# A change to a kernel

A Trainium2 kernel in raw Bass. Each change is traced through the code before it is run; then its result is given, and at the end why.

## The inputs

The reference program's inputs, by name, type and shape:

~~~text
x: float32 [4, 512, 256]
ctx_1024: float32 [4, 1601, 256]
mask_SxS2_ik0: int32 [512, 1601]
g_xattn: float32 [1]
g_ffn: float32 [1]
L0_xattn_Wq: float32 [256, 256]
L0_xattn_bq: float32 [256]
L0_xattn_Wk: float32 [256, 256]
L0_xattn_bk: float32 [256]
L0_xattn_Wv: float32 [256, 256]
L0_xattn_bv: float32 [256]
L0_xattn_Wo: float32 [256, 256]
L0_xattn_bo: float32 [256]
L0_ffn_W1: float32 [1024, 256]
L0_ffn_b1: float32 [1024]
L0_ffn_W2: float32 [256, 1024]
L0_ffn_b2: float32 [256]
~~~

## The kernel

This version passes the check below. Parts that the changes do not touch are left out, as marked.

~~~python
from contextlib import ExitStack
import concourse.bass as bass
from concourse import mybir
F32 = mybir.dt.float32
F32R = mybir.dt.float32r
BF16 = mybir.dt.bfloat16
I32 = mybir.dt.int32
ALU = mybir.AluOpType
ACT = mybir.ActivationFunctionType
AX = mybir.AxisListType
P = 128
BATCH, TOK, D = 4, 512, 256
KEYS = 1601
FF = 1024
TT = TOK // P
DC = D // P
# ... lines 17 to 19 left out
FT = FF // P
NCH = 4
CW = -(-KEYS2 // NCH)
CW += CW % 2
CSTART = [0] + [KEYS2 - (NCH - 1 - c) * (CW - 2) - (CW - 2) for c in range(1, NCH)]
CEND = CSTART[1:] + [KEYS2]
NS = TT * NCH
AHEAD = 6
HALF = 2 * 4 * P
EPS = 1e-5
SCALE = 0.25
MASKED = -float(2.0 ** 127)
# ... lines 32 to 40 stand in the diff
        u = [f"T{n - AHEAD}"]
        if first:
            u += EXTRA_S.get(n, [])
        if n == NS - 2 and not last:
            u.append("X0")
        if n == NS - 1 and not last:
            u.append("X1")
        plan["score"][n] = u
    plan["drain"] = (["T10", "T11", "T12", "T13"] if last
                     else ["T10", "Q0", "T11", "Q1", "T12", "T13"])
    for k in range(KT):
# ... lines 52 to 56 left out
        if 4 <= k < 12 and not last:
            u.append(f"C{k - 4}")
        if first:
            u += EXTRA_K.get(k, [])
        plan["key"][k] = u
    order = sum((plan["score"][n] for n in range(AHEAD, NS)), []) + plan["drain"]
# ... lines 63 to 69 left out
def by_act(name):
    return name == "Wvo" or name[0] not in NO_ACT
class Batch:
    def __init__(self, b):
        self.b = b
        self.first = isinstance(b, int) and b == 0
        self.last = isinstance(b, int) and b == BATCH - 1
        self.plan, self.order = ((FIRST_PLAN, FIRST) if self.first else
                                 (LAST_PLAN, LAST) if self.last else (MID_PLAN, MID))
    def base(self, order_len, first_len, pro_len):
        if self.first:
            return pro_len
        return (self.b - 1) * order_len + (pro_len + first_len)
    def use(self, name):
        return self.base(len(MID), len(FIRST), len(PRO)) + self.order.index(name)
    def bank(self, name):
        at = 0 if self.first else len(FIRST)
        return (len(PRO) + at + self.order.index(name)) % EB
    def hi(self, name):
        n = [sum(map(by_act, o)) for o in (MID, FIRST, PRO)]
        return self.base(*n) + sum(map(by_act, self.order[:self.order.index(name)]))
assert len(MID) % EB == 0 and NS % SB == 0
def pro_hi(name):
    return sum(map(by_act, PRO[:PRO.index(name)]))
# ... lines 94 to 97 left out
def build(nc, x, ctx_in, mask, g_x, g_f, Wq, bq, Wk, bk, Wv, bv, Wo, bo, W1, b1, W2, b2, out):
    with ExitStack() as stack:
        def sb(name, shape, dt):
            return stack.enter_context(nc.sbuf_tensor(name, shape, dt))
        def sem(name):
            return stack.enter_context(nc.semaphore(name))
# ... lines 104 to 113 left out
        pt_hi, _ = region("pt_hi", [P, KT, TOK], F32R)
        pt_lo, _ = region("pt_lo", [P, KT, TOK], F32R)
        c_hi, c_at = region("c_hi", [P, KT, D], F32R)
        c_lo, _ = region("c_lo", [P, KT, D], F32R)
        cT_hi, _ = region("cT_hi", [P, DC, KEYS2], F32R)
        cT_lo, _ = region("cT_lo", [P, DC, KEYS2], F32R)
        raw, _ = region("raw", [P, KT, D], F32)
        probs, _ = region("probs", [P, 2, KEYS], F32)
        mbias, _ = region("mbias", [P, TT, KEYS], BF16)
        qT_hi, _ = region("qT_hi", [P, DC, TOK], F32R)
        qT_lo, _ = region("qT_lo", [P, DC, TOK], F32R)
        xT_hi, _ = region("xT_hi", [P, DC, TOK], F32R)
        xT_lo, _ = region("xT_lo", [P, DC, TOK], F32R)
        xl, _ = region("xl", [P, TT, D], F32)
        xr, _ = region("xr", [P, TT, D], F32)
        hid, hid_at = region("hid", [P, 2, TOK], F32)
        xn2, _ = region("xn2", [P, TT, D], F32)
        w1T, w1T_at = region("w1T", [P, DC, FF], F32R)
        w2T, w2T_at = region("w2T", [P, FT, D], F32R)
        m_hi, _ = region("m_hi", [P, DC, D], F32R)
        m_lo, _ = region("m_lo", [P, DC, D], F32R)
        vo_hi, _ = region("vo_hi", [P, DC, D], F32R)
        vo_lo, _ = region("vo_lo", [P, DC, D], F32R)
        junk, _ = region("junk", [P, 2, D], BF16)
        U, _ = region("U", [P, D], F32)
        tb1, _ = region("tb1", [P, D], F32)
        tb2, _ = region("tb2", [P, D], F32)
        ident, _ = region("ident", [P, P], F32)
        tmp, _ = region("tmp", [P, 2 * TOK], F32)
        bqc, _ = region("bqc", [P, DC], F32)
        bkc, _ = region("bkc", [P, DC], F32)
        bvc, _ = region("bvc", [P, DC], F32)
        b1c, _ = region("b1c", [P, FT], F32)
        uc, _ = region("uc", [P, 3], F32)
        tg, _ = region("tg", [P, 2], F32)
        graw, _ = region("graw", [P, 2], F32)
        cmax, _ = region("cmax", [P, NCH], F32)
        nmax, _ = region("nmax", [P, TT], F32)
        sums, _ = region("sums", [P, TT, 2], F32)
        tot, _ = region("tot", [P, TT], F32)
        rec, _ = region("rec", [P, TT], F32)
        gain, _ = region("gain", [P, TT], F32)
        r_next, _ = region("r_next", [P, TT], F32)
        r_now, _ = region("r_now", [P, TT], F32)
        stats, _ = region("stats", [P, TT, 6], F32)
        mv, _ = region("mv", [P, TT, 2], F32)
        var, _ = region("var", [P, TT], F32)
        nhalf, _ = region("nhalf", [P, TT], F32)
        rs, _ = region("rs", [P, TT], F32)
        rt, _ = region("rt", [P, TT], F32)
        wsum, _ = region("wsum", [P, 1], F32)
        thr, _ = region("thr", [P, 2], F32)
        gate, _ = region("gate", [P, NS + 5], F32)
        pgate, _ = region("pgate", [P, 2], F32)
        ones, ones_at = region("ones", [P, P], F32)
        assert place[0] <= nc.sbuf_usable_end, place[0]
        mask_i = alias("mask_i", [P, TT, KEYS], I32, c_at)
        wraw = alias("wraw", [P, 4, DC, D], F32, w2T_at)
        wT = alias("wT", [P, 3, DC, D], F32, w1T_at)
        rep = alias("rep", [P, 2, DC, P], F32, w1T_at + 3 * DC * D * 4)
        w1raw = alias("w1raw", [P, FT, D], F32, hid_at)
        w2raw = alias("w2raw", [P, DC, FF], F32, hid_at)
        s_ps = [stack.enter_context(nc.psum_tensor(f"s_ps{i}", [P, 512], F32)) for i in range(SB)]
        e_ps = [stack.enter_context(nc.psum_tensor(f"e_ps{i}", [P, 512], F32)) for i in range(EB)]
        acc = [stack.enter_context(nc.psum_tensor(f"acc{i}", [P, 512], F32)) for i in range(2)]
        e_full, e_hi, e_free = sem("e_full"), sem("e_hi"), sem("e_free")
        s_full, s_biased, s_masked = sem("s_full"), sem("s_biased"), sem("s_masked")
        max_ready, exp_done = sem("max_ready"), sem("exp_done")
        pv_full, attn_hi, attn_split = sem("pv_full"), sem("attn_hi"), sem("attn_split")
        y_full, y_taken = sem("y_full"), sem("y_taken")
        xn_ready, xn2_ready, r_ready = sem("xn_ready"), sem("xn2_ready"), sem("r_ready")
        xl_loaded, xr_loaded, raw_loaded = sem("xl_loaded"), sem("xr_loaded"), sem("raw_loaded")
# ... lines 186 to 191 stand in the diff
        const_ready, ident_zero = sem("const_ready"), sem("ident_zero")
        tern_minus, tern_sum, tern = sem("tern_minus"), sem("tern_sum"), sem("tern")
        h_hi = sem("h_hi")
        wsum_ready, rep_ready = sem("wsum_ready"), sem("rep_ready")
        out_stored = sem("out_stored")
        xv = x.rearrange("b (t p) d -> b p t d", p=P)
        ov = out.rearrange("b (t p) d -> b p t d", p=P)
# ... lines 199 to 204 left out
        def weight_half(h):
            if h < 2:
                return w1raw[:, 4 * h:4 * h + 4, :], tmp[:].rearrange("p (f d) -> p f d", d=D)
            return (w2raw[:, :, (h - 2) * 512:(h - 1) * 512],
                    tmp[:].rearrange("p (c f) -> p c f", c=DC))
        block = stack.enter_context(nc.Block())
        @block.sync
        def _(sp):
            def load_x(dst, b, done):
                sp.dma_start(dst[:], of(xv, b, "b p t d -> (b p) t d")).then_inc(done, 16)
            def load_context(b):
                sp.dma_start(raw[:, 0:KT - 1, :],
# ... lines 217 to 234 stand in the diff
                at = Batch(b)
# ... lines 236 to 242 stand in the diff
                if not at.first:
# ... lines 244 to 250 stand in the diff
                    sp.wait_ge(c_split, b + 1)
                    if at.first:
                        sp.wait_ge(e_full, len(PRO))
                    load_context(b + 1)
                for h in range(2):
                    sp.wait_ge(y_taken, b * TT + 2 * h + 2)
                    sp.dma_start(of(ov, b, "b p t d -> (b p) t d")[:, 2 * h:2 * h + 2, :],
                                 xr[:, 2 * h:2 * h + 2, :]).then_inc(out_stored, 16)
            batch(0)
            with sp.Fori(1, BATCH - 1) as b:
                batch(b)
            batch(BATCH - 1)
# ... lines 263 to 275 stand in the diff
            nc.gpsimd.memset(f32(cT_hi[:, :, KEYS:KEYS2]), 0.0).then_inc(const_ready, 1)
            nc.gpsimd.memset(f32(cT_lo[:, :, KEYS:KEYS2]), 0.0).then_inc(const_ready, 1)
            pool.wait_ge(ident_zero, 1)
            nc.gpsimd.affine_select(out=ident[:], in_=ident[:], compare_op=ALU.not_equal, fill=1.0,
                                    base=0, pattern=[[-1, P]],
                                    channel_multiplier=1).then_inc(const_ready, 1)
            pool.wait_ge(const_ready, 5)
# ... lines 283 to 289 stand in the diff
                for dst, a, z in ((P, 0, KT - 1), (KREM, KT - 1, KT)):
                    ins = nc.gpsimd.tensor_copy(c_hi[0:dst, a:z, :], raw[0:dst, a:z, :])
                ins.then_inc(pool_step, 1)
                pool.wait_ge(pool_step, b + 1)
                for dst, a, z in ((P, 0, KT - 1), (KREM, KT - 1, KT)):
                    ins = nc.gpsimd.tensor_tensor(c_lo[0:dst, a:z, :], raw[0:dst, a:z, :],
                                                  f32(c_hi[0:dst, a:z, :]), ALU.subtract)
                ins.then_inc(c_split, 1)
            def ternarise(half):
                w, t = weight_half(half)
# ... lines 300 to 306 stand in the diff
                    split_context(b)
                pool.wait_ge(e_free, Batch(0).use("bvo") + 1)
                pool.wait_ge(xr_loaded, 16 * b + 16)
                for t in range(TT):
                    ins = nc.gpsimd.tensor_tensor(xr[:, t, :], xr[:, t, :], tb1[:], ALU.add)
                ins.then_inc(xb_ready, 1)
                if at.first:
                    for half in range(4):
                        ternarise(half)
                pool.wait_ge(xn2_ready, b + 1)
# ... lines 317 to 322 stand in the diff
                batch(b)
            batch(BATCH - 1)
        @block.tensor
        def _(pe):
            def begin(count, name, bank):
                if isinstance(count, int) and count < EB:
                    return e_ps[bank]
                pe.wait_ge(e_free, count + (1 - EB))
# ... lines 331 to 333 left out
            def split_product(ps, parts, start, stop):
                for i, (l, r) in enumerate(parts):
                    ins = nc.tensor.matmul(ps, l, r, start=start and i == 0,
                                           stop=stop and i == len(parts) - 1)
                return ins
            def scores(b, n):
                t, c = divmod(n, NCH)
                if not (isinstance(b, int) and b == 0 and n < SB):
                    pe.wait_ge(s_masked, b * NS + (n - SB + 1))
                if t == 0:
                    g = min((CEND[c] - 1) // 512, 3)
                    if isinstance(b, int) and b == 0:
                        pe.wait_ge(e_free, PRO.index(f"C{2 * g + 1}") + 1)
                        pe.wait_ge(const_ready, 5)
                    else:
                        pe.wait_ge(e_free, Batch(b - 1).use(f"C{2 * g + 1}") + 1)
                parts = []
                for d in range(DC):
                    q = slice(t * P, (t + 1) * P)
                    k = slice(CSTART[c], CEND[c])
                    parts += [(qT_hi[:, d, q], cT_hi[:, d, k]), (qT_lo[:, d, q], cT_hi[:, d, k]),
                              (qT_hi[:, d, q], cT_lo[:, d, k])]
                split_product(s_ps[c % SB][:, 0:CEND[c] - CSTART[c]], parts, True, True
                              ).then_inc(s_full, 1)
            def exchange(count, name, bank, b):
                kind, i = name[0], int(name[1:]) if name[1:].isdigit() else 0
                ps = begin(count, name, bank)
                if kind == "T":
                    t, c = divmod(i, 4)
                    pe.wait_ge(exp_done, 2 * TT * b + (2 * t + c // 2 + 1))
                    for j, k in enumerate(range(4 * c, min(4 * c + 4, KT))):
# ... lines 365 to 367 left out
                elif kind in "XY":
                    if kind == "X":
                        pe.wait_ge(xn_ready, b + 1)
                        src = xl
                    else:
                        pe.wait_ge(xn2_ready, b + 1)
                        src = xn2
                    for t in range(TT):
                        ins = turn(ps[:, t * P:(t + 1) * P], src[:, t, i * P:(i + 1) * P], P)
                elif kind == "C":
                    g, d = divmod(i, DC)
                    pe.wait_ge(raw_loaded, 32 * b + 32)
                    for j, k in enumerate(range(4 * g, min(4 * g + 4, KT))):
                        n = min(P, KEYS - k * P)
                        ins = turn(ps[:, j * P:j * P + n], raw[0:n, k, d * P:(d + 1) * P], n)
                elif kind == "Q":
                    if isinstance(b, int) and b == 0:
                        pe.wait_ge(e_free, PRO.index("M") + 1)
                    else:
                        pe.wait_ge(e_free, Batch(b - 1).use("X1") + 1)
                    parts = []
                    for d in range(DC):
                        m = slice(i * P, (i + 1) * P)
                        parts += [(m_hi[:, d, m], xT_hi[:, d, :]), (m_hi[:, d, m], xT_lo[:, d, :]),
                                  (m_lo[:, d, m], xT_hi[:, d, :])]
                    ins = split_product(ps[:], parts, True, True)
                elif kind == "O":
# ... lines 395 to 409 left out
                elif name in ("WqT", "WkT", "WvT"):
                    w = ("WqT", "WkT", "WvT").index(name)
                    pe.wait_ge(vo_loaded if w == 2 else qk_loaded, 32)
                    for e in range(DC):
                        for r in range(DC):
                            ins = turn(ps[:, e * D + r * P:e * D + (r + 1) * P],
                                       wraw[:, w, r, e * P:(e + 1) * P], P)
                elif name in ("M", "Wvo"):
                    pe.wait_ge(e_free, count)
                    w = 0 if name == "M" else 2
                    for r in range(DC):
                        for e in range(DC):
                            right = wT[:, 1, e, :] if name == "M" else wraw[:, 3, e, :]
# ... lines 423 to 425 left out
                elif name == "UC":
                    pe.wait_ge(rep_ready, 1)
                    for col, w, left, right in (
                            (0, D, lambda e: rep[:, 0, e, :], lambda e: wT[:, 0, e, :]),
                            (D, 1, lambda e: rep[:, 0, e, :], lambda e: bqc[:, e:e + 1]),
                            (D + 1, 1, lambda e: wT[:, 1, e, 0:P], lambda e: bqc[:, e:e + 1]),
                            (D + 2, 1, lambda e: wT[:, 1, e, P:D], lambda e: bqc[:, e:e + 1])):
# ... lines 433 to 435 left out
                elif name == "bvo":
                    pe.wait_ge(rep_ready, 2)
                    for e in range(DC):
                        ins = nc.tensor.matmul(ps[:, 0:D], rep[:, 1, e, :], wraw[:, 3, e, :],
                                               start=e == 0, stop=e == DC - 1)
                elif kind == "S":
                    pe.wait_ge(wsum_ready, i)
                    ins = nc.tensor.matmul(ps[:, 0:1], ones[:], wsum[:], start=True, stop=True)
                elif kind == "A":
# ... lines 445 to 465 stand in the diff
            def batch(b):
                at = Batch(b)
                for n in range(AHEAD, NS):
                    scores(b, n)
                    for name in at.plan["score"][n]:
                        one(at, name)
# ... lines 472 to 474 left out
                if not at.first:
                    pe.wait_ge(y_taken, b * TT)
                for k in range(KT):
                    if k % 4 == 0:
                        pe.wait_ge(e_free, at.use(f"T{12 + k // 4}") + 1)
# ... lines 480 to 490 left out
                if not at.last:
                    scores(b + 1, 0)
                    scores(b + 1, 1)
                one(at, "O0")
                one(at, "O1")
                if not at.last:
                    for n in range(2, AHEAD):
                        scores(b + 1, n)
                one(at, "Y0")
                one(at, "Y1")
                pe.wait_ge(e_free, at.use("Y1") + 1)
                one(at, "H0")
                one(at, "H1")
                for f in range(FT):
                    pe.wait_ge(e_free, at.use(f"H{f}") + 1)
                    for t in range(TT):
                        q = slice(t * P, (t + 1) * P)
                        ps = acc[t // 2][:, (t % 2) * D:(t % 2 + 1) * D]
                        for i, h in enumerate((pt_hi, pt_lo)):
# ... lines 510 to 522 left out
        def shape_of(name):
# ... lines 524 to 534 left out
            if kind == "C":
# ... lines 536 to 538 left out
            if name == "M":
                return (m_hi, m_lo), P, lambda a: a[:], DC * D, DC
            if name == "Wvo":
# ... lines 542 to 546 left out
        def _(act):
            def high(count, name, bank, b):
                (dst, _), rows, pick, width, parts = shape_of(name)
                act.wait_ge(e_full, count + 1)
                bias, scale = 0.0, 1.0
                if name[0] == "Q":
                    i = int(name[1])
                    bias = uc[:, 1 + i:2 + i]
                if name == "M":
                    scale = SCALE
                nc.scalar.activation(pick(dst), psum_view(bank, rows, width, parts),
                                     ACT.Identity, bias=bias, scale=scale).then_inc(e_hi, 1)
            def one(at, name):
                if not by_act(name):
                    return
                b = at.b + 1 if name[0] in "XQC" else at.b
                high(at.use(name), name, at.bank(name), b)
            def add_r(b, n):
                t, c = divmod(n, NCH)
                if n == 0:
                    act.wait_ge(r_ready, b + 1)
                act.wait_ge(s_full, b * NS + (n + 1))
                w = CEND[c] - CSTART[c]
                nc.scalar.activation(s_ps[c % SB][:, 0:w], s_ps[c % SB][:, 0:w], ACT.Identity,
                                     bias=r_now[:, t:t + 1]).then_inc(s_biased, 1)
            def exps(b, t, h):
                if h == 0:
                    act.wait_ge(max_ready, b * TT + (t + 1))
# ... lines 575 to 596 stand in the diff
                    add_r(b, n)
                    t, c = divmod(n, NCH)
                    if c == 0:
                        exps(b, t - 1, 1) if t > 1 else None
                    for name in at.plan["score"][n]:
                        one(at, name)
                    if c == NCH - 1 and t < TT - 1:
                        exps(b, t, 0)
                for i, name in enumerate(at.plan["drain"]):
                    one(at, name)
                    if i < 2:
                        exps(b, TT - 1, i)
                for k in range(KT):
                    for name in at.plan["key"][k]:
                        one(at, name)
                act.wait_ge(pv_full, b + 1)
                for d in range(DC):
# ... lines 614 to 620 stand in the diff
                    name = f"H{f}"
                    act.wait_ge(e_full, at.use(name) + 1)
                    if f > 1:
# ... lines 624 to 630 stand in the diff
            batch(BATCH - 1)
        @block.vector
        def _(dve):
            step = {"base": 0, "n": 0}
            def link(ins):
                step["n"] += 1
                ins.then_inc(dve_step, 1)
# ... lines 638 to 640 left out
            def low(count, hi_count, name, bank, b):
# ... lines 642 to 644 left out
                if name[0] == "Q" or name == "M":
                    i = int(name[1]) if name[0] == "Q" else 0
                    ins = nc.vector.scalar_tensor_tensor(
                        out=pick(dlo), in0=ps, in1=hi, op1=ALU.subtract,
                        scalar=uc[:, 1 + i:2 + i] if name[0] == "Q" else SCALE,
                        op0=ALU.add if name[0] == "Q" else ALU.mult)
                else:
                    ins = nc.vector.tensor_tensor(pick(dlo), ps, hi, ALU.subtract)
                ins.then_inc(e_free, 1)
            def take(count, name, bank):
                kind, i = name[0], int(name[1:]) if name[1:].isdigit() else 0
                dve.wait_ge(e_full, count + 1)
                ps = e_ps[bank]
                if name in ("WqT", "WkT", "WvT"):
                    w = ("WqT", "WkT", "WvT").index(name)
                    ins = nc.vector.tensor_copy(
                        wT[:, w, :, :], ps[:].rearrange("p (e r) -> p e r", e=DC))
                elif name == "UC":
                    nc.vector.tensor_copy(U[:], ps[:, 0:D])
                    ins = nc.vector.tensor_scalar(uc[:], ps[:, D:D + 3], SCALE, None, ALU.mult)
                elif name == "bvo":
                    link(nc.vector.tensor_tensor(tb1[:], ps[:, 0:D], tb1[:], ALU.add))
                    nc.vector.tensor_scalar(tb1[:], tb1[:], tg[:, 0:1], None, ALU.mult)
                    ins = nc.vector.tensor_scalar(tb2[:], tb2[:], tg[:, 1:2], None, ALU.mult)
                elif kind == "S":
                    link(nc.vector.tensor_scalar(wsum[:], ps[:, 0:1], 1.0 / (FF * D), 1e-8,
                                                 ALU.mult, ALU.max))
                    nc.vector.tensor_scalar(thr[:, 0:1], wsum[:], 0.5, None, ALU.mult)
                    ins = nc.vector.tensor_scalar(thr[:, 1:2], wsum[:], -0.5, None, ALU.mult)
# ... lines 674 to 679 left out
                ins.then_inc(e_free, 1)
            def one(at, name):
                if by_act(name):
                    b = at.b + 1 if name[0] in "XQC" else at.b
                    low(at.use(name), at.hi(name), name, at.bank(name), b)
                else:
                    take(at.use(name), name, at.bank(name))
            def mask_scores(b, n):
                t, c = divmod(n, NCH)
                dve.wait_ge(s_biased, b * NS + (n + 1))
                pin(n)
                w = min(CEND[c], KEYS) - CSTART[c]
                k = slice(CSTART[c], CSTART[c] + w)
                nc.vector.tensor_tensor_reduce(probs[:, t % 2, k], s_ps[c % SB][:, 0:w], mbias[:, t, k],
                                               1.0, MASKED, ALU.add, ALU.max,
                                               cmax[:, c:c + 1]).then_inc(s_masked, 1)
                if c == NCH - 1:
                    dve.wait_ge(s_masked, b * NS + (n + 1))
                    nc.vector.tensor_reduce(nmax[:, t:t + 1], cmax[:], AX.X, ALU.max,
                                            negate=True).then_inc(max_ready, 1)
            def ln_stats(src):
                for t in range(TT):
                    ins = nc.vector.bn_stats(stats[:, t, :], src[:, t, :])
                link(ins)
                pin(NS if src is xl else NS + 1)
                for t in range(TT):
                    ins = nc.vector.bn_aggr(mv[:, t, :], stats[:, t, :])
                link(ins)
            def ln_seed():
                link(nc.vector.tensor_scalar(var[:], mv[:, :, 1], EPS, None, ALU.add))
                nc.vector.tensor_scalar(nhalf[:], var[:], -0.5, None, ALU.mult)
                link(nc.vector.tensor_scalar(rt[:].bitcast(I32), var[:].bitcast(I32), 1, None,
                                             ALU.logical_shift_right))
                link(nc.vector.tensor_scalar(rs[:].bitcast(I32), rt[:].bitcast(I32), -1.0,
                                             float(RSQRT_SEED), ALU.mult, ALU.add))
            def ln_newton():
                link(nc.vector.tensor_tensor(rt[:], rs[:], rs[:], ALU.mult))
                link(nc.vector.tensor_tensor(rt[:], rt[:], nhalf[:], ALU.mult))
                link(nc.vector.scalar_tensor_tensor(out=rs[:], in0=rt[:], scalar=1.5, in1=rs[:],
                                                    op0=ALU.add, op1=ALU.mult))
            def ln_apply(src, dst, done):
                for t in range(TT):
                    ins = nc.vector.tensor_scalar(dst[:, t, :], src[:, t, :], mv[:, t, 0:1],
                                                  rs[:, t:t + 1], ALU.subtract, ALU.mult)
                ins.then_inc(done, 1)
            def row_terms(b):
                dve.wait_ge(xn_ready, b + 1)
                pin(NS + 4)
                for t in range(TT):
                    ins = nc.vector.tensor_tensor_reduce(junk[:, t % 2, :], xl[:, t, :], U[:],
                                                         SCALE, uc[:, 0:1], ALU.mult, ALU.add,
                                                         r_next[:, t:t + 1])
                    if t % 2:
                        link(ins)
                        pin(NS + 2 + t // 2)
            def publish_r():
                nc.vector.tensor_copy(r_now[:], r_next[:]).then_inc(r_ready, 1)
            def rows_gain(b):
                dve.wait_ge(exp_done, 2 * TT * b + 2 * TT)
                link(nc.vector.tensor_tensor(tot[:], sums[:, :, 0], sums[:, :, 1], ALU.add))
                link(nc.vector.reciprocal(rec[:], tot[:]))
                link(nc.vector.tensor_scalar(gain[:], rec[:], tg[:, 0:1], None, ALU.mult))
            def attended(at, i):
# ... lines 743 to 745 left out
                dve.wait_ge(e_full, at.use(name) + 1)
                for j in range(2):
                    t = 2 * i + j
                    ins = nc.vector.scalar_tensor_tensor(
                        out=xr[:, t, :], in0=e_ps[at.bank(name)][:, j * D:(j + 1) * D],
                        scalar=gain[:, t:t + 1], in1=xr[:, t, :], op0=ALU.mult, op1=ALU.add)
                ins.then_inc(e_free, 1)
            def mask_to_bias(t):
# ... lines 754 to 815 stand in the diff
                            ln_stats(xl)
                        elif n == AHEAD + 4:
                            ln_seed()
                        elif n == AHEAD + 5:
                            ln_newton()
                        elif n == AHEAD + 6:
                            ln_newton()
                            ln_newton()
                        elif n == AHEAD + 7:
                            ln_apply(xl, xl, xn_ready)
                        elif n == AHEAD + 8:
                            row_terms(b + 1)
                for name in at.plan["drain"]:
                    if name == "Q1":
                        publish_r()
                    one(at, name)
                for k in range(KT):
                    for name in at.plan["key"][k]:
# ... lines 834 to 841 stand in the diff
                        sum_of_weights(2)
                for d in range(DC):
                    dve.wait_ge(attn_hi, b * DC + (d + 1))
                    ins = nc.vector.tensor_tensor(pt_lo[:, FT + d, :], acc[d][:],
# ... lines 846 to 852 stand in the diff
                ln_stats(xr)
                if not at.last:
                    mask_scores(b + 1, 2)
                ln_seed()
                if not at.last:
                    mask_scores(b + 1, 3)
                ln_newton()
                ln_newton()
                if not at.last:
                    mask_scores(b + 1, 4)
                ln_newton()
                ln_apply(xr, xn2, xn2_ready)
                if not at.last:
                    mask_scores(b + 1, 5)
                one(at, "Y0")
                one(at, "Y1")
                for f in range(FT):
# ... lines 870 to 872 left out
                    nc.vector.tensor_tensor(pt_lo[:, f, :], hid[:, f % 2, :],
                                            f32(pt_hi[:, f, :]), ALU.subtract).then_inc(e_free, 1)
                for t in range(TT):
# ... lines 876 to 879 left out
                    nc.vector.scalar_tensor_tensor(
                        out=xr[:, t, :], in0=acc[t // 2][:, (t % 2) * D:(t % 2 + 1) * D],
                        scalar=tg[:, 1:2], in1=xr[:, t, :], op0=ALU.mult,
                        op1=ALU.add).then_inc(y_taken, 1)
                return step["n"]
            def sum_of_weights(i):
                src = w1raw if i == 1 else w2raw
                dve.wait_ge(w1_loaded if i == 1 else w2_loaded, 16)
                nc.vector.tensor_reduce(wsum[:], src[:], AX.XY, ALU.add,
# ... lines 889 to 895 stand in the diff
                                               ).then_inc(tern_minus, 1)
            n0 = batch(0, pro_steps)
            with dve.Fori(1, BATCH - 1) as b:
                n1 = batch(b, (b - 1) * BODY_STEPS + (pro_steps + n0))
            assert n1 == BODY_STEPS, n1
            batch(BATCH - 1, (BATCH - 2) * BODY_STEPS + pro_steps + n0)
# ... lines 902 to 921 left out
~~~

## The check

Each version is built for the chip and then run in the instruction-level simulator with its race detector on. The run must end, and the outputs must be finite and agree with the reference within bounds. A version can fail by a data race, a semaphore race, a deadlock, NaN or inf, wrong values, a read of memory that it has not written, or a refusal by the build. The simulator fills memory that was never written with NaN and refuses most reads of bytes that still belong to an earlier tile.

## Change 1, to the kernel above

~~~diff
--- before.py
+++ after.py
@@ -32,9 +32,10 @@
 RSQRT_SEED = 0x5F3759DF
 EB = 4
 SB = 2
-PRO = (["X0", "X1", "WqT", "WkT", "M", "UC", "Q0", "Q1"] + [f"C{i}" for i in range(8)])
-EXTRA_S = {6: ["WvT"], 7: ["Wvo"], 8: ["bvo"], 9: ["S1"], 13: ["A0", "A1"]}
-EXTRA_K = {3: ["A2", "A3"], 6: ["S2"], 9: ["B0", "B1"], 12: ["B2", "B3"]}
+PRO = ["WqT", "WkT", "M", "UC", "X0", "X1", "C0", "C1", "Q0", "Q1"] + [f"C{i}" for i in range(2, 8)]
+PRO_SCORES = {"C3": [0], "C5": [1], "C7": [2, 3, 4, 5]}
+EXTRA_S = {6: ["WvT"], 7: ["Wvo"], 8: ["bvo"], 9: ["S1"]}
+EXTRA_K = {0: ["A0", "A1"], 3: ["A2", "A3"], 6: ["S2"], 9: ["B0", "B1"], 12: ["B2", "B3"]}
 def uses(first, last):
     plan = {"score": {}, "key": {}}
     for n in range(AHEAD, NS):
@@ -186,6 +187,7 @@
         xb_ready, x1b_ready = sem("xb_ready"), sem("x1b_ready")
         c_split, pool_step, dve_step = sem("c_split"), sem("pool_step"), sem("dve_step")
         qk_loaded, vo_loaded, bias_loaded = sem("qk_loaded"), sem("vo_loaded"), sem("bias_loaded")
+        qk_bias_loaded, pool_mask_ready = sem("qk_bias_loaded"), sem("pool_mask_ready")
         mask_loaded = [sem(f"mask_loaded{t}") for t in range(TT)]
         mask_ready = sem("mask_ready")
         w1_loaded, w2_loaded, gate_ready = sem("w1_loaded"), sem("w2_loaded"), sem("gate_ready")
@@ -217,18 +219,32 @@
                              of(cfull, b, "b p t d -> (b p) t d")).then_inc(raw_loaded, 16)
                 sp.dma_start(raw[0:KREM, KT - 1, :],
                              of(crem, b, "b p d -> (b p) d")).then_inc(raw_loaded, 16)
+            def load_weight(i, w, done):
+                sp.dma_start(wraw[:, i, :, :], w.rearrange("(c p) n -> p c n", p=P)
+                             ).then_inc(done, 16)
+            def load_column(dst, src, done):
+                sp.dma_start(dst[:], src.rearrange("(c p) -> p c", p=P),
+                             allow_slow_non_contiguous=True).then_inc(done, 16)
+            load_weight(0, Wq, qk_loaded)
+            load_weight(1, Wk, qk_loaded)
             load_x(xl, 0, xl_loaded)
-            for i, w in enumerate((Wq, Wk)):
-                sp.dma_start(wraw[:, i, :, :], w.rearrange("(c p) n -> p c n", p=P)
-                             ).then_inc(qk_loaded, 16)
+            load_column(bkc, bk, qk_bias_loaded)
+            load_column(bqc, bq, qk_bias_loaded)
             load_context(0)
             for t in range(TT):
                 sp.dma_start(mask_i[:, t, :], mask[t * P:(t + 1) * P, :]
                              ).then_inc(mask_loaded[t], 16)
                 if t == 1:
-                    for i, w in ((2, Wv), (3, Wo)):
-                        sp.dma_start(wraw[:, i, :, :], w.rearrange("(c p) n -> p c n", p=P)
-                                     ).then_inc(vo_loaded, 16)
+                    for i, g in enumerate((g_x, g_f)):
+                        sp.dma_start(graw[:, i:i + 1], g.partition_broadcast(P)
+                                     ).then_inc(bias_loaded, 16)
+                    load_column(bvc, bv, bias_loaded)
+                    load_weight(2, Wv, vo_loaded)
+                    load_weight(3, Wo, vo_loaded)
+                    for dst, src in ((tb1, bo), (tb2, b2)):
+                        sp.dma_start(dst[:], src.partition_broadcast(P)).then_inc(bias_loaded, 16)
+                    load_column(b1c, b1, bias_loaded)
+                if t == 2:
                     sp.dma_start(w1raw[:], W1.rearrange("(t p) d -> p t d", p=P)
                                  ).then_inc(w1_loaded, 16)
             def batch(b):
@@ -236,7 +252,6 @@
                 if not at.last:
                     if at.first:
                         sp.wait_ge(r_ready, 1)
-                        sp.wait_ge(e_full, PRO.index("X1") + 1)
                     else:
                         sp.wait_ge(e_full, at.base(len(MID), len(FIRST), len(PRO)))
                     load_x(xl, b + 1, xl_loaded)
@@ -244,7 +259,7 @@
                     sp.wait_ge(out_stored, b * (16 * 2))
                 load_x(xr, b, xr_loaded)
                 if at.first:
-                    sp.wait_ge(tern, 2)
+                    sp.wait_ge(e_full, at.use("A3") + 1)
                     sp.dma_start(w2raw[:], W2.rearrange("(c p) f -> p c f", p=P)
                                  ).then_inc(w2_loaded, 16)
                 if not at.last:
@@ -263,13 +278,6 @@
             sp.wait_ge(out_stored, BATCH * 2 * 16)
         @block.gpsimd
         def _(pool):
-            for dst, src in ((bqc, bq), (bkc, bk), (bvc, bv), (b1c, b1)):
-                pool.dma_start(dst[:], src.rearrange("(c p) -> p c", p=P),
-                               allow_slow_non_contiguous=True).then_inc(bias_loaded, 16)
-            for i, g in enumerate((g_x, g_f)):
-                pool.dma_start(graw[:, i:i + 1], g.partition_broadcast(P)).then_inc(bias_loaded, 16)
-            for dst, src in ((tb1, bo), (tb2, b2)):
-                pool.dma_start(dst[:], src.partition_broadcast(P)).then_inc(bias_loaded, 16)
             nc.gpsimd.memset(ident[:], 0.0).then_inc(ident_zero, 1)
             nc.gpsimd.memset(ones[:], 1.0).then_inc(const_ready, 1)
             nc.gpsimd.memset(pgate[:], 0.0).then_inc(const_ready, 1)
@@ -283,7 +291,8 @@
             def split_context(b):
                 pool.wait_ge(raw_loaded, 32 * b + 32)
                 if isinstance(b, int) and b == 0:
-                    pool.wait_ge(mask_ready, TT)
+                    pool.wait_ge(mask_ready, 1)
+                    pool.wait_ge(pool_mask_ready, TT - 1)
                 else:
                     pool.wait_ge(pv_full, b)
                 nc.gpsimd.tensor_tensor(pgate[:, 0:1], pgate[:, 1:2], pgate[:, 1:2], ALU.add)
@@ -300,7 +309,7 @@
                 pool.wait_ge(tern_minus, half + 1)
                 nc.gpsimd.tensor_tensor(t, t, w, ALU.add).then_inc(tern_sum, 1)
                 pool.wait_ge(tern_sum, half + 1)
-                nc.gpsimd.tensor_tensor(t, w, t, ALU.subtract).then_inc(tern, 1)
+                nc.gpsimd.tensor_tensor(w, w, t, ALU.subtract).then_inc(tern, 1)
             def batch(b):
                 at = Batch(b)
                 if not at.first:
@@ -317,6 +326,10 @@
                 for t in range(TT):
                     ins = nc.gpsimd.tensor_tensor(xr[:, t, :], xr[:, t, :], tb2[:], ALU.add)
                 ins.then_inc(x1b_ready, 1)
+            for t in range(1, TT):
+                pool.wait_ge(mask_loaded[t], 16)
+                nc.gpsimd.tensor_scalar(mbias[:, t, :], mask_i[:, t, :], 0, MASKED, ALU.is_equal,
+                                        ALU.mult).then_inc(pool_mask_ready, 1)
             split_context(0)
             batch(0)
             with pool.Fori(1, BATCH - 1) as b:
@@ -445,21 +458,21 @@
                     pe.wait_ge(tern, i // 2 + 1)
                     for f in range(4):
                         ins = turn(ps[:, f * P:(f + 1) * P],
-                                   tmp[:, f * D + (i % 2) * P:f * D + (i % 2 + 1) * P], P)
+                                   w1raw[:, 4 * (i // 2) + f, (i % 2) * P:(i % 2 + 1) * P], P)
                 elif kind == "B":
                     pe.wait_ge(tern, 2 + i // 2 + 1)
                     for f in range(2):
                         for d in range(DC):
-                            at = d * 512 + (2 * (i % 2) + f) * P
+                            at = (2 * i + f) * P
                             ins = turn(ps[:, f * D + d * P:f * D + (d + 1) * P],
-                                       tmp[:, at:at + P], P)
+                                       w2raw[:, d, at:at + P], P)
                 ins.then_inc(e_full, 1)
             def prologue():
                 pe.wait_ge(const_ready, 5)
                 for i, name in enumerate(PRO):
                     exchange(i, name, i % EB, 0)
-                for n in range(AHEAD):
-                    scores(0, n)
+                    for n in PRO_SCORES.get(name, []):
+                        scores(0, n)
             def one(at, name):
                 b = at.b + 1 if name[0] in "XQC" else at.b
                 exchange(at.use(name), name, at.bank(name), b)
@@ -575,22 +588,11 @@
                 v = probs[:, t % 2, 0:HALF] if h == 0 else probs[:, t % 2, HALF:KEYS]
                 nc.scalar.activation(v, v, ACT.Exp, bias=nmax[:, t:t + 1],
                                      accum_out=sums[:, t, h:h + 1]).then_inc(exp_done, 1)
-            act.wait_ge(bias_loaded, 8 * 16)
-            nc.scalar.activation(tg[:], graw[:], ACT.Tanh).then_inc(gate_ready, 1)
-            for i, name in enumerate(PRO):
-                if name == "Q0":
-                    act.wait_ge(e_free, PRO.index("UC") + 1)
-                if by_act(name):
-                    high(i, name, i % EB, 0)
-            def head(b):
-                add_r(b, 0)
-                add_r(b, 1)
-                add_r(b, 2)
-                add_r(b, 3)
-                exps(b, 0, 0)
-                exps(b, 0, 1)
-                add_r(b, 4)
-                add_r(b, 5)
+            def head(b, n):
+                add_r(b, n)
+                if n == NCH - 1:
+                    exps(b, 0, 0)
+                    exps(b, 0, 1)
             def batch(b):
                 at = Batch(b)
                 for n in range(AHEAD, NS):
@@ -614,7 +616,8 @@
                     nc.scalar.activation(pt_hi[:, FT + d, :], acc[d][:],
                                          ACT.Identity).then_inc(attn_hi, 1)
                 if not at.last:
-                    head(b + 1)
+                    for n in range(AHEAD):
+                        head(b + 1, n)
                 one(at, "Y0")
                 one(at, "Y1")
                 for f in range(FT):
@@ -624,7 +627,16 @@
                         act.wait_ge(e_free, at.use(f"H{f - 2}") + 1)
                     nc.scalar.activation(hid[:, f % 2, :], e_ps[at.bank(name)][:], ACT.Gelu,
                                          bias=b1c[:, f:f + 1]).then_inc(e_hi, 1)
-            head(0)
+            for i, name in enumerate(PRO):
+                if name == "Q0":
+                    act.wait_ge(e_free, PRO.index("UC") + 1)
+                if by_act(name):
+                    high(i, name, i % EB, 0)
+                if name == "C7":
+                    act.wait_ge(bias_loaded, 6 * 16)
+                    nc.scalar.activation(tg[:], graw[:], ACT.Tanh).then_inc(gate_ready, 1)
+                for n in PRO_SCORES.get(name, []):
+                    head(0, n)
             batch(0)
             with act.Fori(1, BATCH - 1) as b:
                 batch(b)
@@ -754,62 +766,57 @@
                 dve.wait_ge(mask_loaded[t], 16)
                 nc.vector.tensor_scalar(mbias[:, t, :], mask_i[:, t, :], 0, MASKED, ALU.is_equal,
                                         ALU.mult).then_inc(mask_ready, 1)
-            dve.wait_ge(xl_loaded, 16)
-            ln_stats(xl)
-            ln_seed()
-            for _ in range(3):
-                ln_newton()
-            ln_apply(xl, xl, xn_ready)
-            dve.wait_ge(bias_loaded, 8 * 16)
-            dve.wait_ge(const_ready, 5)
-            dve.wait_ge(gate_ready, 1)
-            for e in range(DC):
-                ins = nc.vector.tensor_scalar(rep[:, 0, e, :], ones[:], bkc[:, e:e + 1], None,
-                                              ALU.mult)
-            ins.then_inc(rep_ready, 1)
-            for e in range(DC):
-                ins = nc.vector.tensor_scalar(rep[:, 1, e, :], ones[:], bvc[:, e:e + 1], None,
-                                              ALU.mult)
-            ins.then_inc(rep_ready, 1)
+            def replicate(i, column):
+                for e in range(DC):
+                    ins = nc.vector.tensor_scalar(rep[:, i, e, :], ones[:], column[:, e:e + 1],
+                                                  None, ALU.mult)
+                ins.then_inc(rep_ready, 1)
+            def head(b, n):
+                mask_scores(b, n)
             for i, name in enumerate(PRO):
                 if by_act(name):
                     low(i, pro_hi(name), name, i % EB, 0)
                 else:
                     take(i, name, i % EB)
-                if name == "UC":
-                    dve.wait_ge(e_free, i + 1)
+                if name == "WkT":
+                    dve.wait_ge(xl_loaded, 16)
+                    ln_stats(xl)
+                    dve.wait_ge(qk_bias_loaded, 32)
+                    dve.wait_ge(const_ready, 5)
+                    replicate(0, bkc)
+                    ln_seed()
+                    for _ in range(3):
+                        ln_newton()
+                    ln_apply(xl, xl, xn_ready)
+                if name == "X1":
+                    dve.wait_ge(e_free, PRO.index("UC") + 1)
                     row_terms(0)
                     publish_r()
-            mask_to_bias(0)
-            def head_a(b):
-                mask_scores(b, 0)
-                mask_scores(b, 1)
-            mask_to_bias_at = {AHEAD: 2, AHEAD + 2: 3}
-            dve.wait_ge(mask_ready, 1)
-            head_a(0)
-            mask_scores(0, 2)
-            mask_scores(0, 3)
-            mask_to_bias(1)
-            dve.wait_ge(mask_ready, 2)
-            mask_scores(0, 4)
-            mask_scores(0, 5)
+                if name == "C1":
+                    mask_to_bias(0)
+                    dve.wait_ge(mask_ready, 1)
+                for n in PRO_SCORES.get(name, []):
+                    if n == NCH:
+                        dve.wait_ge(pool_mask_ready, 1)
+                    head(0, n)
+            dve.wait_ge(bias_loaded, 6 * 16)
+            replicate(1, bvc)
             pro_steps = step["n"]
             def batch(b, base):
                 at = Batch(b)
                 step["base"], step["n"] = base, 0
                 for n in range(AHEAD, NS):
-                    if at.first and n in mask_to_bias_at:
-                        mask_to_bias(mask_to_bias_at[n])
-                        dve.wait_ge(mask_ready, mask_to_bias_at[n] + 1)
+                    if at.first and n % NCH == 0:
+                        dve.wait_ge(pool_mask_ready, n // NCH)
                     mask_scores(b, n)
                     for name in at.plan["score"][n]:
                         one(at, name)
                         if at.first and name == "S1":
                             half_ternary(0)
-                        if at.first and name == "A1":
-                            half_ternary(1)
                     if at.first and n == AHEAD + 1:
                         sum_of_weights(1)
+                    if at.first and n == NS - 1:
+                        half_ternary(1)
                     if not at.last:
                         if n == AHEAD + 3:
                             dve.wait_ge(xl_loaded, 16 * b + 32)
@@ -834,8 +841,8 @@
                         one(at, name)
                         if at.first and name == "S2":
                             half_ternary(2)
-                        if at.first and name == "B1":
-                            half_ternary(3)
+                    if at.first and k == 8:
+                        half_ternary(3)
                     if k == 1:
                         rows_gain(b)
                     if at.first and k == 5:
@@ -846,7 +853,8 @@
                                                   f32(pt_hi[:, FT + d, :]), ALU.subtract)
                 ins.then_inc(attn_split, 1)
                 if not at.last:
-                    head_a(b + 1)
+                    mask_scores(b + 1, 0)
+                    mask_scores(b + 1, 1)
                 attended(at, 0)
                 attended(at, 1)
                 dve.wait_ge(e_free, at.use("O1") + 1)
@@ -889,7 +897,10 @@
                                         apply_absolute_value=True).then_inc(wsum_ready, 1)
             def half_ternary(h):
                 w, t = weight_half(h)
-                dve.wait_ge(e_free, Batch(0).use(("S1", "A1", "S2", "B1")[h]) + 1)
+                if h % 2 == 0:
+                    dve.wait_ge(e_free, Batch(0).use(("S1", "S2")[h // 2]) + 1)
+                if h > 0:
+                    dve.wait_ge(tern, h)
                 link(nc.vector.tensor_scalar(t, w, thr[:, 0:1], None, ALU.is_gt))
                 nc.vector.scalar_tensor_tensor(out=t, in0=w, scalar=thr[:, 1:2], in1=t,
                                                op0=ALU.is_lt, op1=ALU.subtract
~~~

### Trace

1. Hunks in order.
 - Constants: `PRO` is reordered, `PRO_SCORES` is new, and A0/A1 move to key step 0.
 - Semaphores: `qk_bias_loaded` and `pool_mask_ready` are added.
 - SP: loads are reordered, biases and gates move from Pool to SP, and W1 loads after mask 2.
 - SP batch: the `e_full` wait on X1 goes, and the W2 load waits on A3.
 - Pool: its DMAs are removed, `split_context` waits on two semaphores for the masks, ternary results are written to `w`, and masks 1 to 3 are converted there.
 - PE: A and B read `w1raw` and `w2raw`, and prologue scores are interleaved with `PRO`.
 - ACT: `head` takes n, and tanh follows C7.
 - DVE: layer norm, `replicate`, mask 0 and scores are interleaved; `half_ternary` gets new waits.

2. New prologue indices: WqT 0, WkT 1, M 2, UC 3, X0 4, X1 5, C0 6, C1 7, Q0 8, Q1 9, C2 10, C3 11, C4 12, C5 13, C6 14, C7 15. Old indices: X0 0, X1 1, M 4, Q0 6, Q1 7, C0 8, C1 9. `e_free` rises once per item, in this order, from DVE. Positional waits that named one item to cover another therefore need testing.

3. Does Q0 still wait for all of `xT`? Q0 reads `xT_hi[:, d, :]` and `xT_lo[:, d, :]` for d = 0 and 1, and the d = 1 half comes from X1. Its waits are `pe.wait_ge(e_free, PRO.index("M") + 1)`, which is now 3, and `begin`, with count + 1 - EB = 8 + 1 - 4 = 5. The value 5 covers items 0 to 4, so X0 is covered; X1 needs 6. Earlier PE waits are lower: C0 needs 3 and C1 needs 4, besides `raw_loaded`, which is a DMA count and says nothing about X1. In the old order M was item 4, so waiting for 5 covered X0 and X1.

4. Could another edge cover X1? DVE finishes item 5 with `low`, whose subtract writes `xT_lo[:, 1, :]` and then increments `e_free` to 6. ACT writes `xT_hi[:, 1, :]` and increments `e_hi`, which no printed PE line waits on. PE issued X1's transposes itself, but that orders only the PSUM write, not the evacuation by ACT and DVE. The architecture page of the Trainium skill says that engines run in parallel and synchronise only through semaphores. Q0 therefore reads bytes of X1 that nothing orders with their writes. Physically the context load may delay C0 long enough for X1 to be evacuated, so the values may happen to be right here, but the accesses are unordered.

5. Do scores(0, 0) wait for Q0 and Q1? They come after C3. With KEYS2 at 1602, as `cT_hi[:, :, KEYS:KEYS2]` and the even width suggest, CW is 402 and CEND[0] is 402, so g = 0. The wait is `PRO.index("C1") + 1` = 8. C3's `begin` also needs 11 - 3 = 8. Q0 and Q1 need 9 and 10. For n < SB the `s_masked` wait is skipped. So PE may read `qT_hi` and `qT_lo` before ACT and DVE write them.

6. This second gap is also likely in time. After C1, DVE runs `mask_to_bias(0)` and waits for `mask_ready` before it takes Q0, so `e_free` stands at 8 while a 1601-wide conversion runs. PE needs only C2 and C3 transposes before the scores. `qT_lo` would be NaN fill at that read, and the later DVE write is unordered with it. In the old order C1 was 9, so its wait of 10 covered Q1 at 7. Scores(0, 1), after C5, wait for C3 + 1 = 12 and so cover Q1.

7. Was the removed `gate_ready` wait needed for `tg`? ACT issues tanh before `head(0, 2)`. DVE waits `s_biased` for scores 2 to 8 before bvo reads `tg`. The PSUM page of the Trainium skill says ScalarE's queue is strict FIFO and that engine-attached updates fire at completion. ACT's later increment thus follows tanh, and this suspicion closes.

8. Do the load counts match? `bias_loaded` receives g_x, g_f, bvc, tb1, tb2, b1c: six increments of 16, against waits of 96. `qk_bias_loaded` receives two, against 32. The DMA page asks for the full increment, and both waits take it. `bqc` reaches PE through `rep_ready`, which DVE raises after the 32. This closes.

9. May SP overwrite `xl` with X1's `e_full` wait gone? `r_ready` comes from `publish_r`, after DVE's `low` of X1, which follows PE's transposes, and after `row_terms` reads `xl`. That closes.

10. Is the in-place ternary consistent? Pool's first add reads `w`, then writes `t`; after `tern_sum` it writes `w - t` to `w`. PE waits `tern` before reading. For B, (2i + f) * P gives columns 0 to 1023 over i = 0 to 3, matching the two 512-column halves. DVE reuses `tmp` after `tern` of the previous half. The W2 load, which overwrites the same bytes as W1, waits for A3's `e_full`, the last PE read of `w1raw`. These close.

11. Pool's mask conversion reads SBUF `mask_i` and writes SBUF `mbias`, legal for GpSimd, which may not touch PSUM. DVE waits n // NCH at each row, and 1 before score 4. `split_context` waits `mask_ready` 1 and `pool_mask_ready` 3 before writing `c_hi` over `mask_i`. These close.

12. Two faults remain. Q0 against X1's writes of `xT` is met first and is unordered on every schedule. Scores(0, 0) against Q0 and Q1's writes of `qT` follows. With the race detector on, the forecast is a data race in SBUF between PE's reads and the evacuations; a report of a read of memory that it has not written, from the second gap, is the alternative.

Verdict before the run: it fails with a data race (chance of passing: 3 in 100).

### Result

The version failed with a data race.

~~~text
RaceCondition: Single-core race (core 0)
READ(xT_hi_60) without proper synchronization with prior op WRITE(xT_hi_60) which is Activation instruction #3, but this READ is only synchronized with Activation instructions through #2.
Prior Instruction I-2103 : ACT Activation wait:S[e_full]>=6 out=[dt.float32r@xT_hi_60_set+512:[[1024, 128], [1, 512]]] in=[dt.float32@e_ps1_set:[[512, 128], [1, 512]], 0, 1, 0] func=ActivationFunctionType.Identity  update:S[e_hi]++1
Current Instruction I-372 :  PE Matmult out=[dt.float32@e_ps0_set:[[512, 128], [1, 512]]] in=[dt.float32r@xT_hi_60_set+512:[[1024, 128], [1, 512]], dt.float32r@m_hi_68_set+256:[[512, 128], [1, 128]]] start_tensor_calc=False stop_tensor_calc=False tile_size=(128, 128) tile_position=(0, 0) 
~~~

## Trying a fix

Steps 3 and 4 found this: PE matmul I-372, in Q0, reads the half of `xT_hi` that starts at element 512, written by Activation instruction #3, I-2103, for X1, while its waits reach Activation #2. The repair must cover X1 here, and Q1 before scores(0, 0), the same slip from steps 5 and 6.

~~~diff
--- before.py
+++ after.py
@@ -357,5 +357,5 @@
                     g = min((CEND[c] - 1) // 512, 3)
                     if isinstance(b, int) and b == 0:
-                        pe.wait_ge(e_free, PRO.index(f"C{2 * g + 1}") + 1)
+                        pe.wait_ge(e_free, max(PRO.index(f"C{2 * g + 1}"), PRO.index("Q1")) + 1)
                         pe.wait_ge(const_ready, 5)
                     else:
@@ -396,5 +396,5 @@
                 elif kind == "Q":
                     if isinstance(b, int) and b == 0:
-                        pe.wait_ge(e_free, PRO.index("M") + 1)
+                        pe.wait_ge(e_free, max(PRO.index("M"), PRO.index("X1")) + 1)
                     else:
                         pe.wait_ge(e_free, Batch(b - 1).use("X1") + 1)
~~~

Q0 now waits for 6, which follows both evacuations of X1, since DVE waits on `e_hi` before its subtract. Scores(0, 0) waits for 10, which covers Q1. Neither wait can deadlock: PE has issued every item counted, and DVE reaches Q1 without needing a score. The step counts and buffers stay as they are. The remaining risk is a hidden fault in the moved weight, mask or gate accesses, some of whose lines are left out. Chance of passing: 85 in 100.

The patched version passed the check.

The run confirms that waits of 6 and 10 satisfy the check together; neither hunk was run alone, and the patched version was not run on a chip. The patch cures both gaps and keeps the new prologue order. `PRO.index("M")` inside the `max` of the `kind == "Q"` branch never decides, since M is 2 and X1 is 5. The forecast's "DVE waits on `e_hi` before its subtract" rests on left-out lines of `low`.

## Why change 1 failed

The deciding rule, that engines synchronise only through semaphores, is on the architecture page of the Trainium skill. Before the change two positions protected these lines: X0 and X1 stood ahead of M, so Q0's wait for 5 covered both, and Q1 stood ahead of C1, so the wait of scores(0, 0) for 10 covered it.

A chip is exposed too: Q0 could read an unfinished `xT`. How often the context load's delay would hide it was not run.

The trace in hindsight. Steps 3 and 4 decided the case. The message settles the doubt about another covering edge, since it finds order only through ACT instruction 2.

Step 5 rests on an inferred `KEYS2` of 1602; with it, g is 0 and scores(0, 0) wait for 8 where Q1 needs 10. The patched version lacks this second gap, but no run showed it alone. Its NaN outcome in step 6 is a timing guess, not run. Step 9 leans on left-out lines of `low` and `link`. The checks in steps 7 to 11 stand in code that the repair leaves alone and that passed.

To carry over. When a list whose positions serve as semaphore thresholds is reordered, recompute each wait whose count comes from a position, such as `index(...) + 1` or the `count + (1 - EB)` in `begin`, and list which producers it still covers, including those it covered only because they stood earlier.
